# A change to a kernel

A Trainium2 kernel in raw Bass. Each change is traced through the code before it is run; then its result is given, and at the end why.

## The inputs

The reference program's inputs, by name, type and shape:

~~~text
L0_attn_x: float32 [1, 2048, 128]
L0_attn_ln_gamma: float32 [128]
L0_attn_ln_beta: float32 [128]
L0_attn_w_qkv: float32 [128, 384]
L0_attn_b_qkv: float32 [384]
L0_attn_w_out: float32 [128, 128]
L0_attn_b_out: float32 [128]
L0_ffn_ln1_g: float32 [128]
L0_ffn_ln1_b: float32 [128]
L0_ffn_ln2_g: float32 [128]
L0_ffn_ln2_b: float32 [128]
L0_ffn_Wq: float32 [128, 128]
L0_ffn_bq: float32 [128]
L0_ffn_Wk: float32 [128, 128]
L0_ffn_bk: float32 [128]
L0_ffn_Wv: float32 [128, 128]
L0_ffn_bv: float32 [128]
L0_ffn_Wo: float32 [128, 128]
L0_ffn_bo: float32 [128]
L0_ffn_Wr: float32 [128, 8]
L0_ffn_br: float32 [8]
L0_ffn_e_w1: float32 [8, 128, 512]
L0_ffn_e_b1: float32 [8, 512]
L0_ffn_e_w2: float32 [8, 512, 128]
L0_ffn_e_b2: float32 [8, 128]
L1_attn_W_in: float32 [128, 256]
L1_attn_conv_w: float32 [256, 1, 4]
L1_attn_conv_b: float32 [256]
L1_attn_W_x: float32 [256, 40]
L1_attn_W_dt: float32 [8, 256]
L1_attn_b_dt: float32 [256]
L1_attn_A_log: float32 [256, 16]
L1_attn_D: float32 [256]
L1_attn_W_out: float32 [256, 128]
L1_ffn_weight: float32 [128, 128]
L1_ffn_alpha: float32 [1]
L1_ffn_bias: float32 [128]
L2_attn_Wq: float32 [128, 128]
L2_attn_bq: float32 [128]
L2_attn_Wk: float32 [128, 128]
L2_attn_bk: float32 [128]
L2_attn_Wv: float32 [128, 128]
L2_attn_bv: float32 [128]
L2_attn_Wo: float32 [128, 128]
L2_attn_bo: float32 [128]
L2_attn_orf: float32 [32, 8]
L2_ffn_rW1: float32 [64, 128]
L2_ffn_rb1: float32 [64]
L2_ffn_ln_g: float32 [64]
L2_ffn_ln_b: float32 [64]
L2_ffn_rW2: float32 [8, 64]
L2_ffn_rb2: float32 [8]
L2_ffn_qW: float32 [8, 128, 128]
L2_ffn_qb: float32 [8, 128]
L2_ffn_kW: float32 [8, 128, 128]
L2_ffn_kb: float32 [8, 128]
L2_ffn_vW: float32 [8, 128, 128]
L2_ffn_vb: float32 [8, 128]
L2_ffn_oW: float32 [8, 128, 128]
L2_ffn_ob: float32 [8, 128]
L3_attn_conv_w: float32 [4, 1, 128]
L3_attn_conv_b: float32 [128]
L3_attn_Wp: float32 [128, 128]
L3_attn_bp: float32 [128]
L3_attn_Ws: float32 [128, 64]
L3_attn_bs: float32 [64]
L3_attn_A_log: float32 [64]
L3_attn_dt_log: float32 [64]
L3_attn_Wo: float32 [64, 128]
L3_attn_bo: float32 [128]
L3_ffn_W_router: float32 [128, 4]
L3_ffn_W1: float32 [4, 128, 512]
L3_ffn_b1: float32 [4, 512]
L3_ffn_Wo: float32 [512, 128]
L3_ffn_bo: float32 [128]
L3_ffn_ln_gamma: float32 [128]
L3_ffn_ln_beta: float32 [128]
~~~

## The kernel

This version passes the check below. Parts that the changes do not touch are left out, as marked.

~~~python
import concourse.bass as bass
from concourse import mybir
from contextlib import ExitStack
import numpy as np
F32 = mybir.dt.float32
BF16 = mybir.dt.bfloat16
ALU = mybir.AluOpType
ACT = mybir.ActivationFunctionType
X = mybir.AxisListType.X
P = 128
T = 2048
NT = T // P
# ... lines 13 to 30 left out
class Core:
    def __init__(self, nc, ctx):
        self.nc, self.layer, self.sems = nc, "", []
        sb = self.sb
        self.x = sb(ctx, "x_residual", [P, NT, P], F32)
        self.n = sb(ctx, "x_normalised", [P, NT, P], F32)
        self.heads = sb(ctx, "heads_out", [P, NT + 1, P], F32)
# ... lines 38 to 41 left out
        self.qT, self.kT = self.qk[:, 0, :], self.qk[:, 1, :]
# ... lines 43 to 45 left out
        self.identb = sb(ctx, "identity_bf16", [P, P], BF16)
        self.ps = ctx.enter_context(nc.psum_tensor("psum", [P, 8, 512], F32))
    def sb(self, ctx, name, shape, dtype):
        return ctx.enter_context(self.nc.sbuf_tensor(f"{self.layer}{name}", shape, dtype))
    def sem(self, name):
        s = self.nc.alloc_semaphore(name=f"{self.layer}{name}")
        self.sems.append(s)
# ... lines 53 to 59 left out
def column(v):
# ... lines 61 to 89 left out
def transpose_tokens(c, pe, src, bank0, done, src_ready=None):
# ... lines 91 to 105 left out
def evacuate(c, act, src_bank, dst, done, first, out_ready, bias=0.0, scale=1.0):
    for k in range(NC):
        act.wait_ge(done, first + k + 1)
        c.nc.scalar.activation(dst[:, k * 512:(k + 1) * 512], c.ps[:, src_bank + k, :], ACT.Identity,
                               bias=bias, scale=scale).then_inc(out_ready, 1)
def constants(c, ins):
    nc = c.nc
    zeroed, x_loaded = c.sem("identity_zeroed"), c.sem("x_loaded")
    with nc.Block() as block:
# ... lines 115 to 119 left out
        def _(pool):
            nc.gpsimd.memset(c.ident[:, :], 0.0).then_inc(zeroed, 1)
            nc.gpsimd.memset(c.identb[:, :], 0.0).then_inc(zeroed, 1)
            pool.wait_ge(zeroed, 2)
            for m in (c.ident, c.identb):
# ... lines 125 to 127 left out
class Attention:
    def __init__(self, c, ctx):
        sb, nc = c.sb, c.nc
# ... lines 131 to 134 left out
        self.v = sb(ctx, "v_and_ones", [P, 2, NT, H, HD + 1], F32)
        self.q = sb(ctx, "q_parts", [P, 3, NPAIR, P], BF16)
        self.prob = c.qk[:, :, :].rearrange("p a (b j k q) -> p (a b) j k q", b=2, j=2, k=2)
        self.mx = sb(ctx, "chunk_max", [P, H, NC], F32)
# ... lines 139 to 145 stand in the diff
        self.start = sb(ctx, "start_credit", [P, 7], F32)
        self.one = sb(ctx, "one", [P, 1], F32)
        self.ones = sb(ctx, "ones_rows", [3, T], BF16)
        self.wp = sb(ctx, "w_head_order", [P, 2, P], F32)
# ... lines 150 to 155 left out
        self.c, self.at, self.buffers = c, at, buffers
        self.filled, self.ones_set = c.sem("attn_filled"), c.sem("attn_ones_set")
    def gpsimd(self):
        g, at = self.c.nc.gpsimd, self.at
# ... lines 160 to 166 left out
        at = self.at
# ... lines 168 to 173 left out
def store_rows(eng, dram, part, rows, stored):
    n = len(range(NR)[rows])
    for j in range(2):
        eng.dma_start(dram[j, :, :, rows, :].rearrange("p d n t -> (p d) n t"),
# ... lines 178 to 184 left out
    for which, part in enumerate(parts):
# ... lines 186 to 193 left out
class Span:
    def __init__(self, causal):
        self.causal = causal
    def key_tiles(self, tile, u):
        return [kt for kt in (2 * u, 2 * u + 1) if not self.causal or kt <= tile]
    def steps(self, tile):
        return tile // 2 + 1 if self.causal else NT // 2
    def chunks(self, tile):
        return tile // 4 + 1 if self.causal else NC
    def width(self, tile, chunk):
        return P * (tile % 4 + 1) if self.causal and chunk == tile // 4 else 512
    def step_base(self, tile):
        return sum(4 * self.steps(i) for i in range(tile)) if self.causal else tile * (2 * NT)
    def max_base(self, tile):
        return sum(NPAIR * self.chunks(i) for i in range(tile)) if self.causal else tile * (NPAIR * NC)
class Ring:
    BANK0, BANKS = 4, 3
    def __init__(self, span, lead, tiles, routed):
        self.span, self.lead, self.late = span, lead, 2 if span.causal else 1
        self.tiles, self.routed = tiles, routed
        self.orders = [self.fills(i) for i in range(tiles + 1)]
        self.size = len(self.orders[1])
        self.base = [self.size - len(self.orders[0]) if routed else 0]
        for order in self.orders:
            self.base.append(self.base[-1] + len(order))
        assert not routed or self.base[1] == self.size and self.size % self.BANKS == 0
# ... lines 220 to 239 stand in the diff
            return [(0, 0), (0, 1), "out", "turn", "proj"] if self.routed else ["out"]
        steps = 4 * self.span.steps(i)
        order = [(0, 0), (0, 1)]
        for s in range(steps):
# ... lines 244 to 247 left out
    def place(self, i, name):
        return self.orders[i].index(name)
    def number(self, i, n):
        return self.base[i] + n if isinstance(i, int) else i * self.size + n
    def bank(self, i, n):
        return self.BANK0 + (self.base[i] + n if isinstance(i, int) else n) % self.BANKS
    def free_when(self, i, n):
        return self.number(i, n + 1)
    def read_when(self, i, n):
        return self.number(i, n + 1 + self.BANKS)
def share(n, u, steps):
    return range(u * n // steps, (u + 1) * n // steps)
def attention_loop(c, at, lead, tri=None, routed=None, keys_placed=None):
    nc = c.nc
    G = 4
    tiles = routed.tiles if routed else NT
# ... lines 264 to 269 stand in the diff
        return group, i + ahead
    def exists(tile):
        return routed is not None or tile < tiles
    def each_tile(eng, body):
        if not routed:
            for i in range(tiles):
                body(i)
            return tiles
        for i in range(routed.least):
            body(i)
        rounds = eng.value_load(routed.rounds[0:1, 0:1], min_val=routed.least // 2, max_val=tiles // 2)
        for r in range(routed.least // 2, tiles // 2):
# ... lines 282 to 290 left out
    max_loaded = [c.sem(f"attn_max_loaded{g}") for g in range(G)]
    s1_ready, s1_read = c.sem("attn_s1_ready"), c.sem("attn_s1_read")
    s2_ready, s2_read, pv_done = c.sem("attn_s2_ready"), c.sem("attn_s2_read"), c.sem("attn_pv_done")
    negm_ready, mparts_ready = c.sem("attn_negm_ready"), c.sem("attn_mparts_ready")
    first_rows_turned, first_rows_copied = c.sem("attn_first_rows_turned"), c.sem("attn_first_rows_copied")
    oT_copied, oT_filled = c.sem("attn_oT_copied"), c.sem("attn_oT_filled")
    pool_chain, rden_ready, heads_ready = c.sem("attn_pool_chain"), c.sem("attn_rden_ready"), c.sem("attn_heads_ready")
    if routed:
# ... lines 299 to 302 left out
        first_q_made, first_q_copied = c.sem("attn_first_q_made"), c.sem("attn_first_q_copied")
        w_q_loaded = [c.sem(f"attn_w_q_loaded{k}") for k in range(2)]
        qparts_ready, w_out_loaded, y_stored = c.sem("attn_qparts_ready"), c.sem("attn_w_out_loaded"), c.sem("attn_y_stored")
# ... lines 306 to 309 left out
    with nc.Block() as block:
        @block.sync
        def _(sp):
            def load_q(tile):
# ... lines 314 to 318 left out
                            sp.dma_start(at.q[64 * j + r:64 * j + ROWS:NR, slot, :, :],
                                         routed.qparts[64 * j:64 * j + 64, which, :]).then_inc(loaded, 16)
                else:
                    for j in range(2):
# ... lines 323 to 336 stand in the diff
                load_keys(at, sp, tile % 2, e, 2 * g + pp, k_loaded[tile % 2][g])
            def load_group(tile, g, e):
                for pp in range(2):
                    load_pair(tile, g, pp, e)
# ... lines 341 to 343 left out
            def after_step(i, s):
                sp.wait_ge(s2_read, ring.read_when(i, ring.place(i, (s, 1))))
            def load_w_out(e):
                sp.dma_start(routed.w_out_now[:, :], routed.w_out_dram[bass.ds(e, 1)].rearrange("e p d -> (e p) d")).then_inc(w_out_loaded, 16)
            def load_w_q(tile, e):
                sp.dma_start(routed.w_q_now[:, tile % 2, :], routed.w_q_dram[bass.ds(e, 1)].rearrange("e p d -> (e p) d")).then_inc(w_q_loaded[tile % 2], 16)
            def tile_loads(i):
                for g in range(G):
                    load_later_max(i, g)
                    if g == 0 and i + 2 < tiles:
                        load_q(i + 2)
            def routed_loads(i):
                this, following, e = expert(i), expert(i + 1), expert(i + 2)
                for g in range(G):
                    load_later_max(i, g)
                    if g == 0:
                        load_w_q(i + 2, e)
# ... lines 361 to 363 left out
                    if g == 0:
                        sp.wait_ge(pv_done, span.step_base(i) + 4)
                    load_values(i + 1, g, following)
                    if g == 3:
                        load_q(i + 2)
# ... lines 369 to 375 stand in the diff
                first, second = expert(0), expert(1)
                load_w_q(0, first)
                load_w_q(1, second)
                load_group(0, 0, first)
            load_q(0)
            if routed:
                for g in range(1, G):
                    load_group(0, g, first)
                load_w_out(first)
                for quarter in range(4):
                    load_values(0, quarter, first)
                for g in range(G - 1):
# ... lines 388 to 394 stand in the diff
                pieces_ahead, pieces_placed = (done + 3) * (KL // 2), (done + 1) * (KL // 2)
                sp.wait_ge(y_stored, done * 16)
                for g in range(G):
                    sp.wait_ge(max_loaded[g], done * ML + (ML if g < 2 else 0))
# ... lines 399 to 406 left out
                sp.wait_ge(s2_read, ring.read_when(done, 4))
                sp.dma_start(routed.y_dram[bass.ds(done, 1)].rearrange("a p d -> (a p) d"), routed.y[:, :]).then_inc(last_y_stored, 16)
                sp.wait_ge(last_y_stored, 16)
            else:
                for k in range(2):
                    sp.wait_ge(q_loaded[k], tiles // 2 * QL)
                for g in range(G):
                    sp.wait_ge(max_loaded[g], tiles * ML)
        @block.gpsimd
        def _(pool):
# ... lines 417 to 433 left out
            def split_max(g, tile):
                pool.wait_ge(negm_ready, tile * G + (g + 1))
                split(at.negm[:, 4 * g:4 * g + 4].rearrange("p (a j) -> p j a", j=2), [at.mparts[:, g, :, n, :] for n in range(3)],
                      at.rest[:, g, :].rearrange("p (j a) -> p j a", j=2), link, mparts_ready)
            def split_q():
                split(routed.qT[:, :], [routed.qparts[:, n, :] for n in range(3)], routed.qrest[:, :], link, qparts_ready)
            if routed:
                for k in range(2):
                    if k:
                        pool.wait_ge(q_loaded[0], QL)
                    pool.wait_ge(first_q_copied, k + 1)
                    split_q()
            for g in range(lead):
                split_max(g, 0)
            def divided(i):
                pool.wait_ge(rden_ready, i)
                dst = c.heads[:, 0:1, :] if routed else c.heads[:, i:i + 1, :]
                g_.tensor_tensor(dst.rearrange("p a (h d) -> p (a h) d", d=HD), at.out[:, :, 0:HD],
                                 at.rden[:, :].unsqueeze(2).to_broadcast([P, H, HD]), ALU.mult).then_inc(heads_ready, 1)
            def whole_tile(i):
                if routed:
                    routed.load_index(pool, i + 2, i % 2)
                for g in range(G):
                    group, tile = first_pass_of(i, g)
                    if tri is None and g == 1 and i > 0:
                        divided(i)
                    if routed and g == 0:
                        pool.wait_ge(routed.list_loaded, i * 16 + 48)
# ... lines 462 to 468 stand in the diff
                if tri is not None and i > 0:
                    divided(i)
            done = each_tile(pool, whole_tile)
            divided(done)
            if not routed:
                pool.wait_ge(heads_ready, tiles + 1)
# ... lines 475 to 478 left out
        def _(pe):
            def first_pass(g, unit, tile, halves=(0, 1)):
                chunks = span.chunks(tile)
                pp, chunk = unit // chunks, unit % chunks
                if unit == 0 and 1 in halves:
# ... lines 484 to 487 left out
                    elif tile == 0:
# ... lines 489 to 491 left out
                width = span.width(tile, chunk)
                diagonal = tri is not None and chunk == chunks - 1
                if 1 in halves:
                    pe.wait_ge(s1_read, span.max_base(tile) + (n + 1))
# ... lines 496 to 504 left out
            def second_pass(s, halves, i):
                steps = span.steps(i)
                g, u = s // steps, s % steps
                if u == 0 and 0 in halves:
                    pe.wait_ge(max_loaded[g], i * ML + ML)
                kts = span.key_tiles(i, u)
                diagonal = tri is not None and i in kts
                place = [ring.place(i, (s, j)) for j in range(2)]
                for j in halves:
                    pe.wait_ge(s2_read, ring.free_when(i, place[j]))
                for kk, kt in enumerate(kts):
                    for pp in range(2):
                        pair = 2 * g + pp
                        opening, closing = kk == 0 and pp == 0, kt == kts[-1] and pp == 1
                        for j in halves:
                            last = nc.tensor.matmul(c.ps[:, ring.bank(i, place[j]), (2 * kk + pp) * P:(2 * kk + pp + 1) * P],
# ... lines 521 to 523 left out
                            if closing and not diagonal:
                                last.then_inc(s2_ready, 1)
                if diagonal:
                    kk = len(kts) - 1
                    for j in halves:
                        nc.tensor.matmul(c.ps[:, ring.bank(i, place[j]), 2 * kk * P:(2 * kk + 2) * P], c.identb[:, :],
                                         tri.key[:, :].unsqueeze(1).to_broadcast([P, 2, P]), start=False, stop=True).then_inc(s2_ready, 1)
            def weighted_values(s, i):
                steps = span.steps(i)
                g, u = s // steps, s % steps
                kts = span.key_tiles(i, u)
                for kk, kt in enumerate(kts):
                    for pp in range(2):
                        for j in range(2):
                            m = 2 * pp + j
# ... lines 539 to 547 stand in the diff
                for g in range(G):
                    last = nc.tensor.transpose(c.ps[:, ring.bank(i, n), g * P:(g + 1) * P], at.oTs[:, g * P:(g + 1) * P], c.ident[:, :])
                last.then_inc(s2_ready, 1)
            def turn_heads(i, n):
                pe.wait_ge(heads_ready, i + 1)
                return nc.tensor.transpose(c.ps[:, ring.bank(i, n), 0:P], c.heads[:, 0, :], c.ident[:, :])
            def turn_tokens(i, n):
                pe.wait_ge(routed.gathered[i % 2], (i // 2 + 2) * 16)
                return nc.tensor.transpose(c.ps[:, ring.bank(i, n), P:2 * P], routed.q[:, i % 2, :], c.ident[:, :])
            def project_q(i, n, turned):
# ... lines 558 to 570 stand in the diff
                    turn_out(i, n)
                elif name == "turn":
                    pe.wait_ge(s2_read, ring.free_when(i, n))
# ... lines 574 to 588 stand in the diff
                for s in range(G * steps):
                    g, u = s // steps, s % steps
                    group, tile = first_pass_of(i, g)
                    if exists(tile):
                        for unit in share(2 * span.chunks(tile), u, steps):
                            first_pass(group, unit, tile)
# ... lines 595 to 598 left out
                    if s == last_step and exists(i + 1):
                        second_pass(0, (0, 1), i + 1)
                    if s == 0 and i > 0:
                        before = G * span.steps(i - 1) - 1
                        pe.wait_ge(s2_read, ring.read_when(i - 1, ring.place(i - 1, (before, 1))))
                        weighted_values(before, i - 1)
                    if s == 2:
                        pe.wait_ge(oT_copied, i + 1)
                        pe.wait_ge(s2_read, ring.read_when(i, ring.place(i, (0, 1))))
                        weighted_values(0, i)
                    if s >= 2:
                        pe.wait_ge(s2_read, ring.read_when(i, ring.place(i, (s - 1, 1))))
                        weighted_values(s - 1, i)
            def values_of(s, i):
                pe.wait_ge(s2_read, ring.read_when(i, ring.place(i, (s, 1))))
                weighted_values(s, i)
            def full_tile(i):
                for s in range(2 * NT):
                    g = s // (NT // 2)
                    group, tile = first_pass_of(i, g)
# ... lines 619 to 627 left out
                    for j in range(2):
                        if exists(tile):
                            first_pass(group, s % (NT // 2), tile, (1 - j,))
# ... lines 631 to 634 left out
                    if s + 1 == 2 * NT and exists(i + 1):
                        second_pass(0, (0, 1), i + 1)
            pe.wait_ge(oT_filled, 1)
            if routed:
                for k in range(2):
                    pe.wait_ge(routed.gathered[k], 16)
                    nc.tensor.transpose(c.ps[:, ring.BANK0 + k, P:2 * P], routed.q[:, k, :], c.ident[:, :]).then_inc(first_n_turned, 1)
                for k in range(2):
                    pe.wait_ge(first_n_copied, k + 1)
                    pe.wait_ge(w_q_loaded[k], 16)
                    nc.tensor.matmul(c.ps[:, ring.BANK0 + k, 0:P], routed.w_q_now[:, k, 0:P], routed.turned[:, k, :],
                                     start=True, stop=True).then_inc(first_q_made, 1)
            for g in range(lead):
# ... lines 648 to 658 stand in the diff
            closed = ring.place(tiles - 1, (before, 1))
            if routed:
                pe.wait_ge(s2_read, ring.read_when(done, closed - ring.size))
            else:
                pe.wait_ge(s2_read, ring.read_when(tiles - 1, closed))
            if tri is None:
                weighted_values(before - 1, tiles - 1)
            weighted_values(before, tiles - 1)
            turn_out(done, ring.place(tiles, "out"))
# ... lines 668 to 674 stand in the diff
                kts = len(span.key_tiles(i, s % span.steps(0 if routed else i)))
                act.wait_ge(s2_ready, ring.number(i, n + 1))
                if j == 0:
                    act.wait_ge(pv_done, span.step_base(i) + (s + 1))
                nc.scalar.activation(at.prob[:, s % 4, j, 0:kts, :].rearrange("p k q -> p (k q)"),
                                     c.ps[:, ring.bank(i, n), 0:kts * 2 * P], ACT.Exp, scale=SCALE).then_inc(s2_read, 1)
# ... lines 681 to 686 stand in the diff
                if name == "out":
                    act.wait_ge(heads_ready, i)
                    nc.scalar.activation(at.out[:, :, :], bank.rearrange("p (h n) -> p h n", n=32)[:, :, 0:HD + 1], ACT.Copy).then_inc(s2_read, 1)
                elif name == "turn":
                    first, last = 0 if heads else 1, 2 if tokens else 1
                    nc.scalar.activation(routed.turned[:, first:last, :].rearrange("p a q -> p (a q)"), bank[:, first * P:last * P],
                                         ACT.Copy).then_inc(s2_read, 1)
# ... lines 694 to 704 stand in the diff
                        empty(name, i, n, heads=i > 0)
                    else:
                        probabilities(name[0], name[1], i, n)
                    if name == (1, 1) and i > 0:
                        copy_out_channels(i)
            if routed:
                for k in range(2):
                    act.wait_ge(first_n_turned, k + 1)
                    nc.scalar.activation(routed.turned[:, k, :], c.ps[:, ring.BANK0 + k, P:2 * P], ACT.Copy).then_inc(first_n_copied, 1)
                for k in range(2):
                    act.wait_ge(first_q_made, k + 1)
                    if k:
                        act.wait_ge(qparts_ready, k)
# ... lines 718 to 725 stand in the diff
                    probabilities(0, j, done, j)
            copy_out_channels(done)
            empty("out", done, ring.place(tiles, "out"))
            if routed:
                empty("turn", done, 3, tokens=False)
                empty("proj", done, 4)
        @block.vector
        def _(dve):
            v = nc.vector
            def maximum(g, unit, tile):
                chunks = span.chunks(tile)
                pp, chunk = unit // chunks, unit % chunks
                n = g * 2 * chunks + unit
                dve.wait_ge(s1_ready, span.max_base(tile) + (n + 1))
                v.tensor_reduce(at.mx[:, 4 * g + 2 * pp:4 * g + 2 * pp + 2, chunk],
                                c.ps[:, 2 * (n % 2):2 * (n % 2) + 2, 0:span.width(tile, chunk)], X, ALU.max).then_inc(s1_read, 1)
            def finish_max(g, tile):
                chunks = span.chunks(tile)
                dve.wait_ge(s1_read, span.max_base(tile) + ((g + 1) * 2 * chunks + 2))
                v.tensor_reduce(at.negm[:, 4 * g:4 * g + 4], at.mx[:, 4 * g:4 * g + 4, 0:chunks], X, ALU.max, negate=True).then_inc(negm_ready, 1)
            def inverted(i, n):
                dve.wait_ge(s2_read, ring.read_when(i, n))
                dve.wait_ge(heads_ready, i)
                v.reciprocal(at.rden[:, :], at.out[:, :, HD]).then_inc(rden_ready, 1)
            def whole_tile(i):
                unfinished = None
                for g in range(G):
                    group, tile = first_pass_of(i, g)
                    units = range(2 * span.chunks(tile)) if exists(tile) else []
                    for unit in units:
                        maximum(group, unit, tile)
# ... lines 757 to 771 left out
            v.memset(at.start[:, 1:2], 0.0).then_inc(s2_read, ring.BANKS + ring.base[0])
# ... lines 773 to 775 left out
            if routed:
                v.memset(at.start[:, 5:6], 0.0).then_inc(y_stored, 16)
                v.memset(at.start[:, 6:7], 0.0).then_inc(s2_ready, ring.base[0])
# ... lines 779 to 802 left out
        attention_loop(c, at, 3, keys_placed=keys_placed)
        attention_out(c, w_out, b_out, c.n, then_into_x=True)
def attention_layer(c, at, loads, norms, wq, wk, wv, bq, bk, bv, fixed):
# ... lines 806 to 813 left out
    ps = c.ps
# ... lines 815 to 820 left out
    with nc.Block() as block:
# ... lines 822 to 878 left out
        def _(act):
# ... lines 880 to 886 left out
            for m in range(2):
                act.wait_ge(rest_ready[m], NC)
                nc.scalar.activation(parts[m][1], rest[m], ACT.Copy).then_inc(mid_ready[m], 1)
# ... lines 890 to 933 left out
def l0_ffn(c, at, ins):
# ... lines 935 to 937 left out
    with ExitStack() as ctx:
# ... lines 939 to 954 left out
        bias = c.sb(ctx, "b1_columns", [P, E * 4], F32)
# ... lines 956 to 969 left out
def l0_router(c, ctx, ins, E, mix, bias):
    nc = c.nc
    ps = c.ps
    with ExitStack() as rctx:
# ... lines 974 to 987 left out
        with nc.Block() as block:
# ... lines 989 to 1016 left out
            def _(act):
# ... lines 1018 to 1021 left out
                nc.scalar.activation(bias[:, :], ps[:, 4, 0:E * 4], ACT.Copy).then_inc(b1_ready, 1)
                act.wait_ge(shifted, 1)
                nc.scalar.activation(ex[:, :, :], ex[:, :, :], ACT.Exp).then_inc(exp_ready, 1)
                for k in range(NC):
                    act.wait_ge(mixT_psum, k + 1)
                    nc.scalar.activation(mixT[:, k * 512:(k + 1) * 512], ps[0:E, k, :], ACT.Copy).then_inc(mixT_ready, 1)
# ... lines 1028 to 1054 left out
def experts(c, ctx, E, w1_dram, w2_of, bias, mix):
    nc = c.nc
    ps = c.ps
    F = 4
    K = 2 * NC
    with ExitStack() as ectx:
# ... lines 1061 to 1067 left out
        with nc.Block() as block:
            @block.sync
            def _(sp):
                def load(k, e):
                    sp.dma_start(w1[:, k, :], w1_dram[bass.ds(e, 1)].rearrange("a d f -> d (a f)")).then_inc(w_loaded[k], 16)
                    sp.dma_start(bnow[:, k, :], bias[:, bass.ds(e * F, F)]).then_inc(w_loaded[k], 16)
# ... lines 1074 to 1106 left out
            def _(act):
                nc.scalar.activation(start[:, 0:1], bias[:, 0:1], ACT.Copy).then_inc(gelu_done, 4)
                with act.Fori(0, E // 2) as r:
                    for k in range(K):
# ... lines 1111 to 1113 left out
                        for f in range(F):
                            act.wait_ge(mid_psum, r * K * F + (k * F + f + 1))
                            nc.scalar.activation(mid[:, k % 2, f, :], ps[:, f, :], ACT.Gelu,
                                                 bias=bnow[:, k // NC, f:f + 1]).then_inc(gelu_done, 1)
# ... lines 1118 to 1135 left out
    done = c.sem("residual_done")
# ... lines 1137 to 1156 left out
    link(c.nc.scalar.activation(magnitude, x, ACT.Abs, bias=bias))
    link(c.nc.scalar.activation(magnitude, magnitude, ACT.Exp, scale=-1.0))
    return c.nc.scalar.activation(tail, magnitude, ACT.Ln, bias=1.0)
def l1_mamba(c, ins):
    nc = c.nc
    c.layer = "l1a_"
    DI, DS, KC, R = 2 * P, 16, 4, 8
    ps = c.ps
    dram = nc.dram_tensor("ssm_rows_dram", [2 * DS, T], F32, kind="Internal").ap()
    with ExitStack() as ctx:
# ... lines 1167 to 1170 left out
        rows = BroadcastRows(c, ctx, dram, DS)
        w_out, dvec = c.sb(ctx, "w_out", [P, 2, P], F32), c.sb(ctx, "d", [P, 2], F32)
        with ExitStack() as pctx:
# ... lines 1174 to 1189 left out
            with nc.Block() as block:
# ... lines 1191 to 1220 left out
                def _(act):
# ... lines 1222 to 1228 left out
                    for k in range(NC):
                        act.wait_ge(ssm_psum, k + 1)
                        nc.scalar.activation(ssm[:, k * 512:(k + 1) * 512], ps[0:R + 2 * DS, 4 + k, :], ACT.Copy).then_inc(ssm_ready, 1)
# ... lines 1232 to 1234 left out
                    for h in range(2):
                        act.wait_ge(dt_psum, h + 1)
                        nc.scalar.activation(delta[:, h, :], ps[:, 4 * h:4 * h + 4, :].rearrange("p b n -> p (b n)"), ACT.Identity,
                                             bias=b_dt[:, h:h + 1]).then_inc(dt_ready, 1)
# ... lines 1239 to 1241 left out
                    for h in range(2):
                        act.wait_ge(exp_ready, h + 1)
                        nc.scalar.activation(dx[:, h, :], dx[:, h, :], ACT.Ln, bias=1.0).then_inc(tail_ready, 1)
# ... lines 1245 to 1270 left out
        with nc.Block() as block:
            @block.scalar
            def _(act):
                for k in range(2, NC):
                    for h in range(2):
                        nc.scalar.activation(y[:, h, k * 512:(k + 1) * 512], ps[:, 2 * h + k - 2, :], ACT.Copy).then_inc(y_ready, 1)
# ... lines 1277 to 1308 left out
def mamba_scan(c, ctx, rows, DS, a, dvec, delta, dx, xv):
    nc = c.nc
    ps = c.ps
    TH, S, AHEAD = rows.HALF, 2 * DS, len(rows.buffers)
    U = 4
    with ExitStack() as sctx:
# ... lines 1315 to 1324 left out
        with nc.Block() as block:
# ... lines 1326 to 1333 left out
            def _(act):
                for step in range(2 * S):
# ... lines 1336 to 1339 left out
                    if 2 <= step < S + 2:
                        nc.scalar.activation(carry[:, step - 2:step - 1], u[:, (step - 2) % U, TH - 1:TH], ACT.Copy).then_inc(carried, 1)
                    if step == S + 2:
                        act.wait_ge(added, S)
                        for g in range(2):
                            nc.scalar.activation(dx[:, g, 0:TH], ps[:, 2 * g:2 * g + 2, :].rearrange("p b n -> p (b n)"), ACT.Copy).then_inc(y_copied, 1)
            @block.gpsimd
            def _(pool):
                for step in range(2 * S):
                    b_row, _ = rows.wait(pool, step // 2)
# ... lines 1350 to 1355 left out
            def _(dve):
# ... lines 1357 to 1359 left out
                for step in range(2 * S):
                    _, c_row = rows.wait(dve, step // 2)
# ... lines 1362 to 1387 left out
def l1_ternary(c, ins):
    nc = c.nc
    c.layer = "l1f_"
    ps = c.ps
    with ExitStack() as ctx:
        w, wt = c.sb(ctx, "w", [P, P], F32), c.sb(ctx, "w_ternary", [P, 2, P], F32)
        wT = c.sb(ctx, "wT", [P, P], F32)
        alpha, bias = c.sb(ctx, "alpha", [P, 1], F32), c.sb(ctx, "bias", [P, P], F32)
# ... lines 1396 to 1400 left out
        with nc.Block() as block:
# ... lines 1402 to 1432 left out
            def _(act):
                act.wait_ge(wT_psum, 1)
                nc.scalar.activation(wT[:, :], ps[:, 6, 0:P], ACT.Copy).then_inc(wT_ready, 1)
                norm.scalar(act, c.nT)
def l2_performer(c, ins):
    nc = c.nc
    c.layer = "l2a_"
    M, G, EPS = 32, 4, 1e-6
    W = 4 * (HD + 1)
    ps = c.ps
    with ExitStack() as ctx:
        b_out, woT = c.sb(ctx, "b_out", [P, P], F32), c.sb(ctx, "woT", [P, P], F32)
        with ExitStack() as fctx:
# ... lines 1446 to 1464 left out
            with nc.Block() as block:
# ... lines 1466 to 1484 left out
                def _(pe):
# ... lines 1486 to 1535 left out
                    def project(k):
                        pe.wait_ge(divided, k + 1)
                        for t in range(4):
                            last = nc.tensor.matmul(ps[:, 4 + k, t * P:(t + 1) * P], c.nT[:, (4 * k + t) * P:(4 * k + t + 1) * P], woT[:, :],
                                                    start=True, stop=True)
                        last.then_inc(y_psum, 1)
# ... lines 1542 to 1569 left out
                def _(dve):
# ... lines 1571 to 1593 left out
                    v.tensor_tensor(q2[:, :], c.qT[:, :], c.qT[:, :], ALU.mult).then_inc(q2_ready, 1)
# ... lines 1595 to 1629 left out
        nc, sb = c.nc, c.sb
        self.E = E
        self.tiles = K * T // P - 1 + E
# ... lines 1633 to 1639 left out
        self.qT = sb(ctx, "gathered_qT", [P, P], F32)
        self.qrest = sb(ctx, "gathered_q_rest", [P, P], F32)
        self.turned = sb(ctx, "turned_heads_and_tokens", [P, 2, P], F32)
        self.w_q_now = sb(ctx, "w_q_now", [P, 2, P + 1], F32)
        self.y = sb(ctx, "y", [P, P], F32)
        self.w_out_now = sb(ctx, "w_out_now", [P, P], F32)
# ... lines 1646 to 1668 left out
        attention_loop(c, at, 3, routed=rt)
        l2_collect(c, rt, gate, y_row)
def l2_router(c, ins, rt, E, K, gate, slot, row, y_row, fixed):
    nc, ps = c.nc, c.ps
    W = P // 2
    with ExitStack() as ctx:
# ... lines 1675 to 1685 left out
        before, ones = c.sb(ctx, "before", [P, P], F32), c.sb(ctx, "ones", [P, P], F32)
        counts, offset = c.sb(ctx, "tile_counts", [P, NT, E], F32), c.sb(ctx, "tile_offset", [P, NT, E], F32)
        more, tiles_of = c.sb(ctx, "more", [P, E, NT], F32), c.sb(ctx, "tiles_of", [P, E], F32)
        first, end, index = c.sb(ctx, "first_tile", [P, E], F32), c.sb(ctx, "end_tile", [P, E], F32), c.sb(ctx, "partition", [P, 1], F32)
# ... lines 1690 to 1707 left out
        with nc.Block() as block:
# ... lines 1709 to 1769 left out
            def _(act):
                act.wait_ge(wT_psum, 1)
                nc.scalar.activation(w1T[:, :], ps[:, 4, 0:W], ACT.Copy).then_inc(wT_ready, 1)
                nc.scalar.activation(w2T[:, :], ps[0:W, 4, W:W + E], ACT.Copy).then_inc(wT_ready, 1)
# ... lines 1774 to 1777 left out
                for k in range(NC):
                    act.wait_ge(hT_psum, k + 1)
                    nc.scalar.activation(hT[:, k * 512:(k + 1) * 512], ps[0:W, k, :], ACT.Relu, bias=g0[:, :], scale=g1[:, :]).then_inc(hT_ready, 1)
                act.wait_ge(shifted, 1)
                nc.scalar.activation(probs[:, :, :], probs[:, :, :], ACT.Exp).then_inc(exp_ready, 1)
                for k in range(NC):
                    act.wait_ge(mixT_psum, k + 1)
                    nc.scalar.activation(mixT[:, k * 512:(k + 1) * 512], ps[0:E, k, :], ACT.Copy).then_inc(mixT_ready, 1)
# ... lines 1786 to 1859 left out
def l2_prepare(c, at, ins, rt, slot, row):
    nc, ps = c.nc, c.ps
    E, K = rt.E, 2
    with ExitStack() as ctx:
# ... lines 1864 to 1880 left out
        with nc.Block() as block:
# ... lines 1882 to 1926 left out
            def _(pool):
# ... lines 1928 to 1930 left out
                pool.dma_start(rt.y_dram[used:].rearrange("i p d -> p i d"),
                               blank_y[:, :].unsqueeze(1).to_broadcast([P, rt.tiles + 1 - used, P])).then_inc(y_blanked, 16)
# ... lines 1933 to 1949 left out
            def _(pe):
# ... lines 1951 to 1960 left out
                def project(e, k, r):
                    pe.wait_ge(wT_ready, e * 3 + 3)
                    pe.wait_ge(rest_ready, done(4, e))
                    project_channels(c, wT[:, k, 1, :], c.nT, 0, k_psum)
                    pe.wait_ge(v_ready, done(2, e))
                    values(0, k)
                    pe.wait_ge(w_loaded[1 - k], (r + k) * LOADS + LOADS)
                    transpose_weights(1 - k)
                    pe.wait_ge(v_ready, e * 2 + 3)
                    values(1, k)
# ... lines 1971 to 1974 left out
            def _(act):
                def copy_weights(k, count):
                    act.wait_ge(wT_psum, count)
                    nc.scalar.activation(split_heads(w_q[:, k, 0:P]), head_order(ps[:, 6 + k, 0:P]), ACT.Copy).then_inc(wT_ready, 1)
                    nc.scalar.activation(split_pairs(wT[:, k, 1, :]), pair_order(ps[:, 6 + k, P:2 * P]), ACT.Copy).then_inc(wT_ready, 1)
                    nc.scalar.activation(wT[:, k, 2:4, :].rearrange("p n d -> p (n d)"), ps[:, 6 + k, 2 * P:4 * P], ACT.Copy).then_inc(wT_ready, 1)
                def keys(e, k, r):
                    act.wait_ge(parts_stored[k], done(96, r))
                    act.wait_ge(b_loaded[k], r * BIASES + BIASES)
                    for n in range(NC):
                        act.wait_ge(k_psum, e * 4 + (n + 1))
                        nc.scalar.activation(parts[k][0][:, n * 512:(n + 1) * 512], ps[:, n, :], ACT.Identity, bias=bk[:, k:k + 1]).then_inc(hi_ready, 1)
                    act.wait_ge(rest_ready, done(4, e + 1))
                    nc.scalar.activation(parts[k][1][:, :], rest, ACT.Copy).then_inc(mid_ready, 1)
# ... lines 1989 to 2035 left out
def l3_state(c, ins):
# ... lines 2037 to 2039 left out
    ps = c.ps
    with ExitStack() as ctx:
# ... lines 2042 to 2057 left out
        with nc.Block() as block:
# ... lines 2059 to 2081 left out
            def _(act):
# ... lines 2083 to 2086 left out
                nc.scalar.activation(u[:, :], flat(4), ACT.Identity, bias=bs[:, :]).then_inc(u_ready, 1)
# ... lines 2088 to 2091 left out
                nc.scalar.activation(c_t[:, :], flat(4), ACT.Tanh, bias=bp[:, 1:2]).then_inc(c_ready, 1)
# ... lines 2093 to 2120 left out
def l3_ffn(c, ins, out):
# ... lines 2122 to 2126 left out
    ps = c.ps
    with ExitStack() as ctx:
# ... lines 2129 to 2143 left out
        with nc.Block() as block:
# ... lines 2145 to 2178 left out
            def _(act):
                norm.scalar(act, c.nT)
                act.wait_ge(hot_psum, 1)
                nc.scalar.activation(hot[:, :], hot_bank, ACT.Copy).then_inc(hot_ready, 1)
# ... lines 2183 to 2206 left out
        with nc.Block() as block:
# ... lines 2208 to 2264 left out
            def _(dve):
# ... lines 2266 to 2273 left out
                def finish(k):
                    sl, tiles = slice(4 * k, 4 * k + 4), range(4 * k, 4 * k + 4)
# ... lines 2276 to 2335 left out
def kernel(**inputs):
# ... lines 2337 to 2347 left out
    for i, (shape, dtype) in enumerate(_OUTS):
        dt = _mybir.dt.from_np(_np.dtype(dtype))
        outs.append(nc.dram_tensor(f"out_{i}_dram", shape, dt, kind="ExternalOutput").ap())
# ... lines 2351 to 2353 left out
~~~

## The check

Each version is built for the chip and then run in the instruction-level simulator with its race detector on. The run must end, and the outputs must be finite and agree with the reference within bounds. A version can fail by a data race, a semaphore race, a deadlock, NaN or inf, wrong values, a read of memory that it has not written, or a refusal by the build. The simulator fills memory that was never written with NaN and refuses most reads of bytes that still belong to an earlier tile. The race detector takes semaphore waits and drains, with what follows from them, as order. Queue order serves between TensorE's matmuls and transposes, except in the row-tile case below; on another engine it does not order a compute instruction's write after an earlier compute instruction's read, whatever the distance. It also counts as data races, when nothing orders them, two engines on one PSUM bank and 32-partition quadrant, reads included; two matmuls from different row tiles of one tiling mode into one bank and quadrant; and two Pool instructions in which different Q7 cores both read or both write the same 16 partitions, the cores being counted from each operand's start partition. A wait on an engine's compute instruction covers its earlier compute instructions. Most reads of SBUF or PSUM bytes last written under another tensor's name are refused, padding included.

## Change 1, to the kernel above

~~~diff
--- before.py
+++ after.py
@@ -139,7 +139,7 @@
         self.negm = sb(ctx, "minus_max", [P, H], F32)
         self.rest = sb(ctx, "minus_max_rest", [P, 4, 4], F32)
         self.mparts = sb(ctx, "minus_max_parts", [P, 4, 2, 3, 2], BF16)
-        self.mrow = sb(ctx, "minus_max_rows", [12, 4, P], BF16)
+        self.mrow = sb(ctx, "minus_max_rows", [24, 4, P], BF16)
         self.oTs = sb(ctx, "out_channels", [P, 512], F32)
         self.out = sb(ctx, "out_and_denominators", [P, H, HD + 1], F32)
         self.rden = sb(ctx, "denominators", [P, H], F32)
@@ -220,20 +220,20 @@
     def rows_in(self, g):
         ahead, group = divmod(g + self.lead - self.late, 4)
         return group, ahead
+    def turned_with(self, group):
+        return (group,) if self.span.causal else (group - 1, group) if group % 2 else ()
     def due(self, i, s):
         steps = self.span.steps(i)
         g, u = s // steps, s % steps
         names = []
         if u == min(2 if self.span.causal else 3, steps - 1):
             group, ahead = self.rows_in(g)
-            if self.routed or i + ahead < self.tiles:
+            if self.turned_with(group) and (self.routed or i + ahead < self.tiles):
                 names.append(f"rows{group}")
         if i > 0 and s == min(4, 4 * steps - 2):
             names.append("out")
-        if self.routed and s in (14, 17):
-            names.append("turn" if s == 14 else "q")
-        if self.routed and i > 0 and s == 20:
-            names.append("proj")
+        if self.routed and s in (14, 20):
+            names.append("turn" if s == 14 else "q_proj")
         return names
     def fills(self, i):
         if i == self.tiles:
@@ -264,6 +264,7 @@
     span = Span(tri is not None)
     ring = Ring(span, lead, tiles, routed is not None)
     SLOTS = 3
+    FIRST_ROWS = lead - ring.late if span.causal else 1
     oT = c.ps[:, 7, :]
     def first_pass_of(i, g):
         ahead, group = divmod(g + lead, G)
@@ -323,14 +324,16 @@
                         sp.dma_start(at.q[64 * j:64 * j + ROWS, slot, :, :],
                                      at.q_dram[j].rearrange("p d r t -> (d r) p t")[:, :, tile * P:(tile + 1) * P]).then_inc(loaded, 16)
             def load_max(g, tile):
+                first, column = (0, g) if span.causal else (12 * (g % 2), g // 2)
                 for j in range(2):
                     sp.dma_start(at.q[64 * j + ROWS:64 * j + ROWS + 3, tile % SLOTS, 2 * g:2 * g + 2, :],
-                                 at.mrow[6 * j:6 * j + 6, g, :]).then_inc(max_loaded[g], 16)
+                                 at.mrow[first + 6 * j:first + 6 * j + 6, column, :]).then_inc(max_loaded[g], 16)
             def load_later_max(i, g):
                 group, ahead = ring.rows_in(g)
-                if exists(i + ahead):
+                if exists(i + ahead) and ring.turned_with(group):
                     sp.wait_ge(s2_read, ring.read_when(i, ring.place(i, f"rows{group}")))
-                    load_max(group, i + ahead)
+                    for turned in ring.turned_with(group):
+                        load_max(turned, i + ahead)
             def expert(tile):
                 return sp.value_load(routed.expert_of[0:1, tile:tile + 1], min_val=0, max_val=routed.E - 1)
             def load_pair(tile, g, pp, e):
@@ -369,7 +372,7 @@
                     after_step(i, 8 * g + 7)
                     load_pair(keys_of[0], keys_of[1], 1, keys_of[2])
                     if g == 3 and i > 0:
-                        sp.wait_ge(s2_read, ring.read_when(i, ring.place(i, "proj")))
+                        sp.wait_ge(s2_read, ring.read_when(i, ring.place(i, "q_proj")))
                         sp.dma_start(routed.y_dram[i], routed.y[:, :]).then_inc(y_stored, 16)
                         load_w_out(this)
             if routed:
@@ -388,7 +391,7 @@
                     load_group(1, g, second)
             load_q(1)
             for g in range(lead - ring.late):
-                sp.wait_ge(first_rows_copied, g + 1)
+                sp.wait_ge(first_rows_copied, g + 1 if span.causal else 1)
                 load_max(g, 0)
             done = each_tile(sp, routed_loads if routed else tile_loads)
             if routed:
@@ -462,7 +465,7 @@
                         routed.gather(pool, i % 2)
                     if routed and g == 2:
                         pool.wait_ge(q_loaded[(i + 1) % 2], ((i + 1) // 2 + 1) * QL)
-                        pool.wait_ge(s2_read, ring.read_when(i, ring.place(i, "q")))
+                        pool.wait_ge(s2_read, ring.read_when(i, ring.place(i, "q_proj")))
                         split_q()
                     if exists(tile):
                         split_max(group, tile)
@@ -539,9 +542,9 @@
                             last = nc.tensor.matmul(oT[32 * m:32 * m + HD + 1, g * P:(g + 1) * P], vx(i)[:, kt, 4 * g + m, :],
                                                     at.prob[:, s % 4, j, kk, pp * P:(pp + 1) * P], start=kt == 0, stop=u == steps - 1 and kt == kts[-1])
                 last.then_inc(pv_done, 1)
-            def turn_rows(g, bank):
-                return nc.tensor.transpose(c.ps[:, bank, :].bitcast(BF16)[0:12, 0:P],
-                                           at.mparts[:, g, :, :, :].rearrange("p j n a -> p (j n a)"), c.identb[:, :])
+            def turn_rows(groups, bank):
+                return nc.tensor.transpose(c.ps[:, bank, :].bitcast(BF16)[0:12 * len(groups), 0:P],
+                                           at.mparts[:, groups[0]:groups[-1] + 1, :, :, :].rearrange("p g j n a -> p (g j n a)"), c.identb[:, :])
             def turn_out(i, n):
                 pe.wait_ge(s2_read, ring.free_when(i, n))
                 pe.wait_ge(oT_copied, i + 1)
@@ -558,13 +561,13 @@
                 pe.wait_ge(s2_read, ring.free_when(i, n))
                 pe.wait_ge(s2_read, ring.read_when(i, turned))
                 pe.wait_ge(w_q_loaded[i % 2], (i // 2 + 2) * 16)
-                nc.tensor.matmul(c.ps[:, ring.bank(i, n), 0:P], routed.w_q_now[:, i % 2, 0:P], routed.turned[:, 1, :],
-                                 start=True, stop=True).then_inc(s2_ready, 1)
+                return nc.tensor.matmul(c.ps[:, ring.bank(i, n), P:2 * P], routed.w_q_now[:, i % 2, 0:P], routed.turned[:, 1, :],
+                                        start=True, stop=True)
             def project(i, n, turned):
                 pe.wait_ge(s2_read, ring.free_when(i, n))
                 pe.wait_ge(s2_read, ring.read_when(i, turned))
                 pe.wait_ge(w_out_loaded, i * 16)
-                nc.tensor.matmul(c.ps[:, ring.bank(i, n), 0:P], routed.turned[:, 0, :], routed.w_out_now[:, :], start=True, stop=True).then_inc(s2_ready, 1)
+                return nc.tensor.matmul(c.ps[:, ring.bank(i, n), 0:P], routed.turned[:, 0, :], routed.w_out_now[:, :], start=True, stop=True)
             def side_work(i, g, name):
                 n = ring.place(i, name)
                 if name == "out":
@@ -574,15 +577,15 @@
                     if i > 0:
                         turn_heads(i, n)
                     turn_tokens(i, n).then_inc(s2_ready, 1)
-                elif name == "proj":
-                    project(i, n, ring.place(i, "turn"))
-                elif name == "q":
-                    project_q(i, n, ring.place(i, "turn"))
+                elif name == "q_proj":
+                    if i > 0:
+                        project(i, n, ring.place(i, "turn"))
+                    project_q(i, n, ring.place(i, "turn")).then_inc(s2_ready, 1)
                 else:
                     group, ahead = ring.rows_in(g)
                     pe.wait_ge(s2_read, ring.free_when(i, n))
                     pe.wait_ge(mparts_ready, (i + ahead) * G + (group + 1))
-                    turn_rows(group, ring.bank(i, n)).then_inc(s2_ready, 1)
+                    turn_rows(ring.turned_with(group), ring.bank(i, n)).then_inc(s2_ready, 1)
             def causal_tile(i):
                 steps = span.steps(i)
                 last_step = G * steps - 1
@@ -648,11 +651,13 @@
                 for unit in range(2 * span.chunks(0)):
                     first_pass(g, unit, 0)
                 if g > 0 and g - 1 < lead - ring.late:
-                    if routed and g > 1:
-                        pe.wait_ge(first_q_copied, 2)
-                    pe.wait_ge(mparts_ready, g)
-                    turn_rows(g - 1, ring.BANK0 + 3 - g).then_inc(first_rows_turned, 1)
-            pe.wait_ge(first_rows_copied, lead - ring.late)
+                    groups = ring.turned_with(g - 1)
+                    if groups:
+                        if routed:
+                            pe.wait_ge(first_q_copied, 2)
+                        pe.wait_ge(mparts_ready, g)
+                        turn_rows(groups, ring.BANK0 + 3 - g).then_inc(first_rows_turned, 1)
+            pe.wait_ge(first_rows_copied, FIRST_ROWS)
             second_pass(0, (0, 1), 0)
             done = each_tile(pe, causal_tile if tri else full_tile)
             before = G * span.steps(tiles - 1) - 1
@@ -668,7 +673,7 @@
             if routed:
                 pe.wait_ge(s2_read, ring.free_when(done, 3))
                 turn_heads(done, 3).then_inc(s2_ready, 1)
-                project(done, 4, 3)
+                project(done, 4, 3).then_inc(s2_ready, 1)
         @block.scalar
         def _(act):
             def probabilities(s, j, i, n):
@@ -681,6 +686,9 @@
             def copy_out_channels(i):
                 act.wait_ge(pv_done, span.step_base(i) + 4)
                 nc.scalar.activation(at.oTs[:, :], oT, ACT.Copy).then_inc(oT_copied, 1)
+            def copy_rows(group, bank):
+                rows, column = (12, group) if span.causal else (24, group // 2)
+                return nc.scalar.activation(at.mrow[0:rows, column, :], bank.bitcast(BF16)[0:rows, 0:P], ACT.Copy)
             def empty(name, i, n, heads=True, tokens=True):
                 bank = c.ps[:, ring.bank(i, n), :]
                 act.wait_ge(s2_ready, ring.number(i, n + 1))
@@ -694,11 +702,14 @@
                 elif name == "proj":
                     act.wait_ge(y_stored, i * 16)
                     nc.scalar.activation(routed.y[:, :], bank[:, 0:P], ACT.Copy).then_inc(s2_read, 1)
-                elif name == "q":
+                elif name == "q_proj":
+                    if heads:
+                        act.wait_ge(y_stored, i * 16)
+                        nc.scalar.activation(routed.y[:, :], bank[:, 0:P], ACT.Copy)
                     act.wait_ge(qparts_ready, i + 2)
-                    nc.scalar.activation(routed.qT[:, :], bank[:, 0:P], ACT.Identity, bias=routed.w_q_now[:, i % 2, P:P + 1]).then_inc(s2_read, 1)
+                    nc.scalar.activation(routed.qT[:, :], bank[:, P:2 * P], ACT.Identity, bias=routed.w_q_now[:, i % 2, P:P + 1]).then_inc(s2_read, 1)
                 else:
-                    nc.scalar.activation(at.mrow[:, int(name[4]), :], bank.bitcast(BF16)[0:12, 0:P], ACT.Copy).then_inc(s2_read, 1)
+                    copy_rows(int(name[4]), bank).then_inc(s2_read, 1)
             def whole_tile(i):
                 for n, name in enumerate(ring.orders[i]):
                     if isinstance(name, str):
@@ -718,8 +729,9 @@
                     nc.scalar.activation(routed.qT[:, :], c.ps[:, ring.BANK0 + k, 0:P], ACT.Identity,
                                          bias=routed.w_q_now[:, k, P:P + 1]).then_inc(first_q_copied, 1)
             for g in range(lead - ring.late):
-                act.wait_ge(first_rows_turned, g + 1)
-                nc.scalar.activation(at.mrow[:, g, :], c.ps[:, ring.BANK0 + 2 - g, :].bitcast(BF16)[0:12, 0:P], ACT.Copy).then_inc(first_rows_copied, 1)
+                if ring.turned_with(g):
+                    act.wait_ge(first_rows_turned, g + 1 if span.causal else 1)
+                    copy_rows(g, c.ps[:, ring.BANK0 + 2 - g, :]).then_inc(first_rows_copied, 1)
             done = each_tile(act, whole_tile)
             if routed:
                 for j in range(2):
~~~

### Trace

1. Hunks in order.
- `mrow` grows from 12 to 24 partitions; bytes per partition are unchanged.
- `turned_with` pairs groups in the non-causal case. `due` drops `rows0` and `rows2`, and merges `q` and `proj` into `q_proj` at s=20.
- `FIRST_ROWS` is added.
- `load_max` and `load_later_max` use new row and column indices. The wait in `load_later_max` becomes conditional.
- The SP and Pool waits name `q_proj`.
- `turn_rows` takes a group tuple. The `project*` functions return the matmul, and q moves to columns P:2P.
- The first rows are one transpose into one bank. ACT gains `copy_rows` and a `q_proj` branch.

2. Ring counts, routed. A tile i≥1 has 64 probability fills, `rows3`, `rows1`, `out`, `turn` and `q_proj`, which is 69. 69 % 3 = 0. Tile 0 has 68, so base[0]=1 and base[1]=69, and the assert holds. Starting credit on `s2_read` is 3+1=4, and `free_when(0,0)`=2. The first reuse is n=3, which needs 5 and therefore one ACT read. After tile 0 the count is 4+68=72=69+3, as register-held tile numbers require.

3. Opening banks. Now (0,0) is bank 5 and (0,1) is bank 6 when routed; they are 4 and 5 otherwise. `turn_rows((0,1), BANK0+1)` uses bank 5 at g=2, and ACT at g=1 reads `BANK0 + 2 - 1`, also bank 5. Can the transpose meet ACT's read of the first q in bank 5? `pe.wait_ge(first_q_copied, 2)` precedes it. Can the second pass meet the rows copy? `pe.wait_ge(first_rows_copied, FIRST_ROWS)` with value 1 orders it.

4. Layout. `p g j n a` gives row 12*(g%2)+6j+2n+a, column g//2. `load_max` reads `first + 6*j` with first=12*(g%2). For g=3, j=1 that is rows 18:24 of column 1. The transpose has 24 output partitions and 128 bf16 columns; the even, unit-step output fits the word-pair rule that the Trainium skill gives for 2-byte transposes on its PSUM page. Causal keeps 12 rows and column = group.

5. Lifetime of `mparts`. Group 2 of tile i is now read at s=11 of tile i. Pool rewrites it for tile i+1 after `negm_ready`, which follows DVE maxima that wait `s1_ready` from first-pass matmuls at s≥24. That chain starts behind the transpose on PE. Group 0 of tile i+1 is written after its first passes of s=8..15 and read at s=27; its previous read was s=27 of tile i-1. Both are ordered. `mrow` column 1 is rewritten at s=11 of tile i; PE waited `max_loaded[2]` and `[3]` for tile i-1 before signalling ACT, so the earlier DMA reads have ended.

6. Merged fill. `project` writes columns 0:P, then `project_q` writes P:2P of the same bank with start=True. The skill's PSUM page says such a start clears bits, not data, and neither group accumulates further, so the first result stays. ACT's y copy has no increment, but the qT activation behind it increments `s2_read`, and a wait on it covers the y copy. `y_stored` reaches i*16 from the memset plus i-1 stores. For i=0, `heads=False` skips y and PE skips `project`.

7. Progress. PE needs `max_loaded[2]` for s=16; SP reaches `rows3` (s=11) after waits at s≤7. Group 0 of tile i+1 is needed at s=31; SP loads it after `rows1` (s=27). Pool's wait on `q_proj` at s=20 comes before the `mparts` that `rows1` needs, and ACT's own need is `qparts_ready` i+2, already met. No cycle shows.

8. Removed waits. `load_later_max(i, g)` formerly waited for every g. Now g=0 gives group 2 and `turned_with(2)`=(), so nothing is waited for; g=2 gives group 0, likewise. What followed the g=0 wait?
- Routed: `load_w_q(i + 2, e)` overwrites `w_q_now[:, i%2]`, last read at tile i-2. SP has waited on `q_proj` of tile i-1 in its g==3 part. For i=0, `first_rows_copied` covers ACT's first q copies. Routed `load_q(i + 2)` is at g==3, after other waits. These are ordered.
- Not routed, not causal: `tile_loads` does `if g == 0 and i + 2 < tiles: load_q(i + 2)` directly after it.

9. Is that `load_q` ordered against readers of its slot? SLOTS=3, so `load_q(i+2)` writes slot (i+2)%3 = (i-1)%3. Take i=1: it writes `at.q[64*j:64*j+ROWS, 0, :, :]`, all pairs. Tile 0 uses slot 0, by `tile % SLOTS`, until its last second pass, s=31, group 3. SP's preceding activity in tile 0 is g=3: wait for `rows1`, placed at s=27, then `load_max(0, 1)` and `load_max(1, 1)`. `tile_loads` has no `after_step`. At tile 1, g=0 there is no wait, so SP goes directly to `load_q(3)`.

10. Where is PE then? The `rows1` read at s=27 proves PE passed that transpose only. Second passes up to s=31 of tile 0 are still to be issued, and they read slot 0 pairs 6 and 7. The old wait was on `rows2` of tile 1 at s=3, behind all tile 0 second passes, so it did order them. The middle trip i=8 does the same: slot 1 is overwritten for tile 10 while tile 7 is at s≥28. The last load, i=13 for tile 15, overwrites slot 0 of tile 12.

11. Could a hidden line close it? Lines 314 to 318 in `load_q` are not shown; the indentation suits a slot assignment, the routed branch and its loops. The printed lines contain no wait for a non-routed load. This path runs: `attention_loop(c, at, 3, keys_placed=keys_placed)` has neither tri nor routed. Causal still waits for each rows name.

12. Weighing. Ring, layout, first rows and the merged fill hold. The one fault is the lost ordering before `load_q(i + 2)` in the plain non-causal loop, a DMA write against PE reads of the same `q_parts` slot. It is missing on every schedule and met in the first attention layer from i=1. Wrong values could follow, but the detector should name the unordered pair first. The forecast is a data race.

Verdict before the run: it fails with a data race (chance of passing: 10 in 100).

### Result

The version failed with a data race.

~~~text
RaceCondition: Single-core race (core 0)
WRITE(q_parts) without proper synchronization with prior op READ(q_parts) which is PE instruction #635, but this WRITE is only synchronized with PE instructions through #587. The current op is SDMA packets on HWDGE queue of SP (qSPDynamicHW) engines 0,1,2,3,4,5,6,7,8,9,10,11,12,13,14,15 (#43 on engine 0).
Prior Instruction I-1892 :  PE Matmult out=[dt.float32@psum_set+2816:[[4096, 128], [1, 128]]] in=[dt.bfloat16@q_parts_set+768:[[3072, 51], [1, 128]], dt.bfloat16@k_parts_set+14208:[[32768, 51], [1, 128]]] start_tensor_calc=True stop_tensor_calc=True tile_size=(64, 128) tile_position=(0, 0) 
Current Instruction I-407 :  SP DMACopy out=[dt.bfloat16@q_parts_set:[[3072, 48], [128, 8], [1, 128]]] in=[dt.bfloat16@q_rows_dram_set+384:[[2048, 48], [98304, 8], [1, 128]]] queue=qSPDynamicHW mode=Copy oob_is_err=True cce_op=AluOpType.bypass single_packet=False ant_dge_precooked=True  update:S[l0a_attn_q_loaded1]+=16
~~~

## Trying a fix

Steps 9 and 10 found this. The write's source offset 384 is tile 3 and its destination is slot 0; PE #635 reads slot 0 at 768, pair 6, with 51 rows. SP is ordered only through PE #587. `load_q(i + 2)` must follow tile i-1's last second pass.

~~~diff
--- before.py
+++ after.py
@@ -355,4 +355,6 @@
                     load_later_max(i, g)
                     if g == 0 and i + 2 < tiles:
+                        if i > 0:
+                            after_step(i - 1, G * span.steps(i - 1) - 1)
                         load_q(i + 2)
             def routed_loads(i):
~~~

`after_step` waits for ACT's read of fill (31, 1) of tile i-1, which follows every PE read of that slot. Tile 0 needs no wait, since slot 2 is fresh. The causal loop already waits for later counts. No cycle arises: those second passes do not need the queries of tile i+2, first used in tile i+1. The remaining risk is a fault in the routed loop's merged fill or left-out lines, which the first race hid. Chance of passing: 88 in 100.

The patched version passed the check.

The run confirms that the wait orders the load, and the routed fault that the forecast feared did not show; the patched version was not run on a chip. It cures the fault and takes back no part of the change. `load_q(i + 2)` gives up only its start before tile i-1's last scores are read. In the causal loop the wait is redundant. A wait on `pv_done` for `span.step_base(i) + 4`, as `routed_loads` has, would serve too.

## Why change 1 failed

The rule is that a DMA write must be ordered, by a wait, an explicit drain or a chain of them, after an engine's earlier reads of its bytes, and it comes from the message and the code. Before the change, the `rows2` wait at s=3 of tile i stood ahead of `load_q(i + 2)` and protected it. A chip is exposed too, since the Trainium skill's overview calls unsynchronised concurrent access to the same memory a real hazard. No run on a chip tested whether the output goes wrong there.

The trace in hindsight. Steps 8 to 10 decided it, reaching the slot, the tile and the readers that the message names.

Step 8 has one false clause: "SP has waited on `q_proj` of tile i-1 in its g==3 part" fails at i=1, because that wait stands under `if g == 3 and i > 0`, so tile 0 has none. There the opening `first_rows_copied` wait covers ACT's earlier first q copies; the conclusion stands.

Step 11 rested on unprinted lines of `load_q`; the message confirms slot 0 for tile 3 and that no wait closed the gap. Step 2 took the fill counts from partly unprinted lines. The patched version keeps the new ring, layout and merged fill, so the simulator accepts them together; no run tested one of them alone.

To carry over. When a change makes a wait conditional or drops it for some indices, list every statement issued after it on that queue, and check what each one overwrites against the last wait that remains, separately for each mode of the loop.
